# A change to a kernel

A Trainium2 kernel in raw Bass. Each change is traced through the code before it is run; then its result is given, and at the end why.

## The inputs

The reference program's inputs, by name, type and shape:

~~~text
L0_attn_x: float32 [2, 1024, 512]
L0_attn_log_decay: float32 [16]
L0_attn_Wq: float32 [512, 512]
L0_attn_Wk: float32 [512, 512]
L0_attn_Wv: float32 [512, 512]
L0_attn_Wo: float32 [512, 512]
L0_attn_Wg1: float32 [512, 32]
L0_attn_Wg2: float32 [32, 512]
L0_attn_norm_w: float32 [512]
L0_ffn_W1: float32 [2048, 512]
L0_ffn_W2: float32 [512, 2048]
L0_ffn_W3: float32 [2048, 512]
L1_attn_z: float32 [4, 512, 512]
L1_attn_W_bc: float32 [128, 512]
L1_attn_W_dt: float32 [512, 64]
L1_attn_b_dt: float32 [512]
L1_attn_A_log: float32 [512, 32]
L1_attn_D_param: float32 [512]
L1_ffn_w_gate_up: float32 [4096, 512]
L1_ffn_w_down: float32 [512, 2048]
~~~

## The kernel

This version passes the check below. Parts that the changes do not touch are left out, as marked.

~~~python
from contextlib import ExitStack
import concourse.bass as bass
from concourse import mybir
F32 = mybir.dt.float32
F32R = mybir.dt.float32r
BF16 = mybir.dt.bfloat16
I32 = mybir.dt.int32
ALU = mybir.AluOpType
ACT = mybir.ActivationFunctionType
P = 128
D = 512
KD = D // P
BATCH, SEQ = 2, 1024
TOK = BATCH * SEQ
TT = 512
NT = TOK // TT
TILES_PER_SEQ = SEQ // TT
HID = 2048
NH, HD = 16, 32
HPT = P // HD
CH = 128
CPT = TT // CH
# ... lines 23 to 25 left out
LOG_EXP = "natural_log_exp_and_others"
HC = 2
NC = HID // P
# ... lines 29 to 38 stand in the diff
    def sb(self, name, shape, dt=F32):
        return self.ctx.enter_context(self.nc.sbuf_tensor(name, shape, dt))
    def ps(self, name, shape, dt=F32):
        return self.ctx.enter_context(self.nc.psum_tensor(name, shape, dt))
    def sem(self, name):
        return self.nc.alloc_semaphore(name)
def tok(t):
    return slice(t * TT, (t + 1) * TT)
def three_passes(pe, out, w_hi, w_lo, x_hi, x_lo, first, last):
# ... lines 48 to 57 stand in the diff
        small = p.sb("attn_small", [P, NH + KD + KD + 1])
        ldt, ldf, nw = small[:, 0:NH], small[:, NH:NH + KD], small[:, NH + KD:NH + 2 * KD]
        wg1 = p.sb("wg1", [P, KD, HD])
        wg2 = p.sb("wg2", [P, D])
        dmask = p.sb("decay_st", [P, HPT, KD, CH])
        qdec = p.sb("q_decay", [P, KD, CH])
        kdec = p.sb("k_decay", [P, D])
        cdec = p.sb("chunk_decay", [P, KD])
        xh = p.sb("attn_x_hi", [P, KD, TT], F32R)
        xl = p.sb("attn_x_lo", [P, KD, TT], F32R)
        qT = p.sb("qT", [P, KD, TT])
        kT = p.sb("kT", [P, KD, TT])
        v = p.sb("v", [P, CPT, D])
        kd = p.sb("k_decayed", [P, CPT, D])
        qd = p.sb("q_decayed", [P, KD, TT])
        live = p.sb("state_live", [P, NT], I32)
        sig = p.sb("gate_tanh_or_og", [P, KD, TT])
# ... lines 75 to 83 stand in the diff
        o_ps = p.ps("o_ps", [P, KD, CH])
        u_ps = p.ps("u_ps", [P, KD, HD])
        proj = p.ps("proj", [P, 2, TT])
        g1_ps = o_ps[:, :, :].rearrange("p m c -> p (m c)")
        s_sm, s_early, s_const, s_aw = p.sem("attn_small_in"), p.sem("const_early_in"), p.sem("const_in"), [p.sem(f"attn_w{i}_in") for i in range(4)]
        s_x = [p.sem(f"x_in{t}") for t in range(NT)]
        s_wh, s_wl = p.sem("attn_w_hi_ready"), p.sem("attn_w_lo_ready")
        s_w2, s_bf, s_had, s_w2h = (p.sem(n) for n in ("w2_in", "butterflies", "w2_transformed", "w2h_stored"))
        s_dexp, s_dm = p.sem("decay_exp"), p.sem("decay_masked")
        s_xh, s_xl = p.sem("attn_xh"), p.sem("attn_xl")
        s_pj = p.sem("proj_done")
        s_at, s_dt = p.sem("proj_taken_by_act"), p.sem("proj_taken_by_dve")
        s_g1p, s_g1 = p.sem("g1_product"), p.sem("g1_ready")
        s_qd = p.sem("qd_ready")
        s_sc, s_pr = p.sem("scores_done"), p.sem("probs_ready")
# ... lines 99 to 104 stand in the diff
        s_x0 = [p.sem(f"x_in0_piece{k}") for k in range(KD)]
        s_w0 = [p.sem(f"attn_w0_in_piece{k}") for k in range(KD)]
        p_xh, p_xl, p_wh, p_wl, p_sq = (p.sem(f"attn_{n}_piece") for n in ("xh", "xl", "w_hi", "w_lo", "squares"))
        def by_piece(k, whole, count, piece):
            return (whole, count) if k == KD - 1 else (piece, k + 1)
        FIRST = (["q"] * KD + ["had0"] * 2 + ["k"] * KD + ["v"] * CPT + ["gate"] * KD + ["had1"] * 2
                 + ["kT"] * CPT)
        SECOND = (["q"] * KD + ["had0"] * 2 + ["norm"] * KD + ["k"] * KD + ["v"] * CPT + ["gate"] * KD
                  + ["had1"] * 2 + ["kT"] * CPT + ["wo"] * KD)
# ... lines 114 to 126 left out
        class Round:
            def __init__(self, t):
                self.t, self.prev, self.items = t, t - 1, PER_ROUND[t]
                self.first, self.tail, self.norms_x = t == 0, t == NT, self.items is NEXT
                self.base = sum(len(items) for items in PER_ROUND[:t])
            def at(self, name, m=0):
                return self.base + [i for i, n in enumerate(self.items) if n == name][m]
            def done(self, name, m=0):
                return self.at(name, m) + 1
            def bank(self, name, m=0):
                return proj[:, self.at(name, m) % 2]
# ... lines 138 to 143 stand in the diff
                def load_x(t):
                    sp.dma_start(x[:, :, t * TT:(t + 1) * TT], x_dram[:, :, t * TT:(t + 1) * TT]).then_inc(s_x[t], 16)
                def load_slice(j):
                    sp.dma_start(had[0][:, :, :].rearrange("p c d -> p (c d)"), w2n[:, j, :]).then_inc(s_w2, 16)
                def load_w(i):
# ... lines 149 to 155 stand in the diff
                    sp.dma_start(x[:, k, 0:TT], x_dram[:, k, 0:TT]).then_inc(s_x0[k], 16)
                    sp.dma_start(raws[0][:, k, :], aw_d[0][:, k, :]).then_inc(s_w0[k], 16)
# ... lines 158 to 164 stand in the diff
                sp.dma_start(wg2[:, :], wg2_d).then_inc(s_sm, 16)
# ... lines 166 to 183 stand in the diff
                    t = rd.t
                    def bank(name, m=0):
                        g = rd.at(name, m)
# ... lines 187 to 189 left out
                    def project(name, w, m, hi, lo, ready=None):
                        out = bank(name, m)
                        for k in range(KD):
                            if ready is not None:
                                for sem, value in ready(k):
                                    pe.wait_ge(sem, value)
# ... lines 196 to 198 left out
                        mm.then_inc(s_pj, 1)
                    def mean_parts():
                        out = bank("mp")
                        pe.wait_ge(*ROUNDS[rd.prev].out("wo", KD - 1))
# ... lines 203 to 205 left out
                        mm.then_inc(s_pj, 1)
                    def square_parts():
# ... lines 208 to 212 left out
                        mm.then_inc(s_pj, 1)
                    def sum_of_parts(name, parts):
                        out = bank(name)
                        pe.wait_ge(*rd.out(parts))
                        pe.matmul(out, const[:, C_SUM:C_SUM + P], part[:, :]).then_inc(s_pj, 1)
                    def norms():
                        if not rd.tail:
                            pe.wait_ge(s_sq, t)
                        for m in range(KD):
                            if rd.tail:
                                pe.wait_ge(*by_piece(m, s_sq, NT, p_sq))
                            pe.matmul(bank("norm", m), const[:, C_HEAD:C_HEAD + P], sq[:, m, :]).then_inc(s_pj, 1)
# ... lines 225 to 227 left out
                    def transform(i):
                        pe.wait_ge(s_bf, BF * (2 * t + i) + BF)
                        for half in range(2):
                            out = bank(f"had{i}", half)
                            rows = had[0][:, half * (NC // 2):(half + 1) * (NC // 2), :]
                            pe.matmul(out, const[:, C_HAD:C_HAD + P],
                                      rows.rearrange("p c d -> p (c d)")).then_inc(s_pj, 1)
# ... lines 235 to 266 left out
                    def state_update(c):
                        pe.wait_ge(*rd.out("kT", c))
# ... lines 269 to 296 left out
                    if rd.first:
                        pe.wait_ge(s_const, 16)
# ... lines 299 to 312 left out
                    for c in range(CPT):
# ... lines 314 to 318 left out
                        mm.then_inc(s_pj, 1)
                    pe.wait_ge(s_g1, t + 1)
                    for m in range(KD):
                        pe.matmul(bank("gate", m), wg2[:, m * P:(m + 1) * P], part[:, :]).then_inc(s_pj, 1)
                    transform(1)
                    for c in range(CPT):
# ... lines 325 to 328 left out
                        mm.then_inc(s_pj, 1)
# ... lines 330 to 338 left out
                for rd in ROUNDS:
                    body(rd)
            @block.scalar
            def _(act):
                def weight_high(i):
                    act.wait_ge(s_aw[i], 16)
                    act.copy(aw_hi[:, i], raws[i % 2][:, :, :]).then_inc(s_wh, 1)
# ... lines 346 to 352 stand in the diff
                    act.wait_ge(s_kd, 16)
                    act.activation(kdec[:, :], kdec[:, :], ACT.Exp,
                                   scale=const[:, C_REV:C_REV + 1]).then_inc(s_dexp, 1)
# ... lines 356 to 362 stand in the diff
                    def take(name, out, f, scale=1.0, ms=range(KD)):
# ... lines 364 to 369 stand in the diff
                    def squares_of_x(ks):
                        for k in ks:
                            if k == KD - 1:
# ... lines 373 to 375 left out
                            if k == 0 and t > 2:
                                act.wait_ge(s_ln, KD * (t - 2))
                            act.activation(lsq[:, k], x[:, k, tok(t - 2)], ACT.Square).then_inc(s_lq, 1)
                    def head_rstd():
                        act.preload_act_table_set(LOG_EXP)
                        eps = const[:, C_EPS:C_EPS + 1]
                        for m in range(KD):
                            act.wait_ge(s_pj, rd.done("norm", m))
                            act.activation(sq[:, m], rd.bank("norm", m), ACT.Ln, bias=eps).then_inc(s_at, 1)
                        if rd.norms_x:
                            act.wait_ge(s_pj, rd.done("vb"))
                            act.activation(lsq[:, 0], rd.bank("vb"), ACT.Ln, bias=eps).then_inc(s_at, 1)
                        for m in range(KD):
                            act.wait_ge(*rd.out("norm", m))
                            act.activation(sq[:, m], sq[:, m], ACT.Exp, scale=-0.5).then_inc(s_sd, 1)
                        if rd.norms_x:
                            act.wait_ge(*rd.out("vb"))
                            act.activation(lsq[:, 0], lsq[:, 0], ACT.Exp, scale=-0.5).then_inc(s_lr, 1)
                    def high_of_normed():
                        act.wait_ge(s_pj, rd.base if rd.tail else rd.done("v", CPT - 1))
                        for k in range(KD):
                            act.wait_ge(s_on, KD * rd.prev + k + 2)
                            act.copy(onh[:, k], on[:, k]).then_inc(s_oh, 1)
                    def take_transformed(i):
                        for half in range(2):
                            act.wait_ge(s_pj, rd.done(f"had{i}", half))
                            act.mul(had[1][:, half * (NC // 2):(half + 1) * (NC // 2), :],
                                    rd.bank(f"had{i}", half).rearrange("p (c d) -> p c d", c=NC // 2),
# ... lines 404 to 409 stand in the diff
                            act.wait_ge(s_x0[k], 16)
                            act.copy(xh[:, k], x[:, k, 0:TT]).then_inc(by_piece(k, s_xh, 1, p_xh)[0], 1)
                            act.wait_ge(s_w0[k], 16)
                            act.copy(aw_hi[:, 0, k], raws[0][:, k]).then_inc(by_piece(k, s_wh, 1, p_wh)[0], 1)
# ... lines 414 to 422 stand in the diff
                        take_parts("mp")
                    if rd.tail:
                        for k in range(KD):
                            act.activation(sq[:, k], og[:, k], ACT.Square, scale=0.5).then_inc(by_piece(k, s_sq, NT, p_sq)[0], 1)
# ... lines 427 to 429 left out
                    if not rd.first:
                        act.activation(sq[:, :, :], og[:, :, :], ACT.Square, scale=0.5).then_inc(s_sq, 1)
# ... lines 432 to 434 left out
                    take("q", qT, ACT.Silu, ms=range(2, 3))
                    if rd.norms_x:
                        squares_of_x(range(2, KD))
                    take("q", qT, ACT.Silu, ms=range(3, KD))
                    take_transformed(0)
                    if rd.norms_x:
                        take_parts("vp")
                    if rd.first:
# ... lines 443 to 449 stand in the diff
                    act.copy(part[:, :], g1_ps).then_inc(s_g1, 1)
                    take("v", v, ACT.Silu, ms=range(1))
                    if rd.first:
                        decays_of_heads(HEADS[5:])
                    take("v", v, ACT.Silu, ms=range(1, KD))
                    if not rd.first:
                        act.wait_ge(s_on, KD * t + 1)
                    take("gate", sig, ACT.Tanh, 0.5)
                    if not rd.first:
                        high_of_normed()
                    else:
# ... lines 461 to 471 stand in the diff
                        pool.wait_ge(s_w2h, 16 * j)
                    for s in range(STAGES):
                        h = 1 << s
                        src = had[s % 2][:, :, :].rearrange("p (g two h) d -> p g two (h d)", two=2, h=h)
                        dst = had[(s + 1) % 2][:, :, :].rearrange("p (g two h) d -> p g two (h d)", two=2, h=h)
# ... lines 477 to 479 left out
                        pool.tensor_tensor(dst[:, :, 1], src[:, :, 0], src[:, :, 1], ALU.subtract).then_inc(s_bf, 1)
                for rd in ROUNDS[:NT]:
                    if not rd.first:
                        pool.wait_ge(s_xh, rd.t + 1)
# ... lines 484 to 491 stand in the diff
                dve.memset(st[:, :, :], 0.0).then_inc(s_zero, 1)
                dve.memset(live[:, :], -1).then_inc(s_zero, 1)
# ... lines 494 to 496 left out
                for k in range(KD):
                    dve.wait_ge(*by_piece(k, s_xh, 1, p_xh))
                    dve.tensor_tensor(xl[:, k], x[:, k, 0:TT], xh[:, k].bitcast(F32), ALU.subtract)\
                       .then_inc(by_piece(k, s_xl, 1, p_xl)[0], 1)
                    dve.wait_ge(*by_piece(k, s_wh, 1, p_wh))
                    dve.tensor_tensor(aw_lo[:, 0, k], raws[0][:, k], aw_hi[:, 0, k].bitcast(F32), ALU.subtract)\
                       .then_inc(by_piece(k, s_wl, 1, p_wl)[0], 1)
                for i in range(1, 4):
                    dve.wait_ge(s_wh, i + 1)
                    dve.tensor_tensor(aw_lo[:, i], raws[i % 2][:, :, :], aw_hi[:, i].bitcast(F32), ALU.subtract).then_inc(s_wl, 1)
# ... lines 507 to 513 stand in the diff
                dve.tensor_scalar(nw, nw, 0.5, None, ALU.mult).then_inc(s_dm, 1)
                dve.wait_ge(s_dm, 2)
                dve.wait_ge(s_wl, 4)
                dve.wait_ge(s_zero, 2 + BATCH)
                def body(rd):
                    t = rd.t
                    def norm_heads():
                        dve.wait_ge(s_og, CPT * t)
                        for m in range(KD):
                            dve.wait_ge(s_sd, KD * rd.prev + m + 1)
                            dve.scalar_tensor_tensor(out=on[:, m], in0=og[:, m, :], scalar=nw[:, m:m + 1],
                                                     in1=sq[:, m], op0=ALU.mult, op1=ALU.mult).then_inc(s_on, 1)
                    def centre_x():
                        dve.wait_ge(s_pj, rd.done("mb"))
# ... lines 528 to 531 left out
                    def scale_x():
                        dve.wait_ge(s_lr, t - 1)
                        for k in range(KD):
                            xt = x[:, k, tok(t - 2)]
                            dve.tensor_tensor(xt, xt, lsq[:, 0], ALU.mult).then_inc(s_ln, 1)
                    def low_of_normed():
                        for k in range(KD):
                            dve.wait_ge(s_oh, KD * rd.prev + k + 1)
                            dve.tensor_tensor(onl[:, k], on[:, k], onh[:, k].bitcast(F32), ALU.subtract).then_inc(s_ol, 1)
                    def add_outputs():
                        for m in range(KD):
                            dve.wait_ge(s_pj, rd.done("wo", m))
# ... lines 544 to 559 left out
                    dve.tensor_tensor(st[:, :, :].rearrange("p m c -> p (m c)").bitcast(I32),
                                      st[:, :, :].rearrange("p m c -> p (m c)").bitcast(I32),
                                      live[:, t:t + 1].to_broadcast([P, KD * HD]),
                                      ALU.bitwise_and).then_inc(s_st, 1)
                    if not rd.first:
                        norm_heads()
                    if rd.norms_x:
                        scale_x()
                    if not rd.first:
                        low_of_normed()
                    for c in range(CPT):
                        dve.wait_ge(s_pj, rd.done("kT", c))
                        dve.tensor_tensor(kd[:, c, :], rd.bank("kT", c), kdec[:, :], ALU.mult)\
                           .then_inc(s_dt, 1)
                    if not rd.first:
                        add_outputs()
                    dve.wait_ge(*rd.out("gate", KD - 1))
                    dve.wait_ge(s_st, (CPT + 1) * t + 1)
                    for c in range(CPT):
                        n = CPT * t + c
                        for j in range(HPT):
                            dve.wait_ge(s_sc, HPT * n + j + 1)
                            dve.tensor_tensor(pr[:, j], scores[:, j], dmask[:, j], ALU.mult).then_inc(s_pr, 1)
# ... lines 583 to 615 left out
NORM_AFTER_SCAN = NORM_BEFORE_FFN[NT:]
NORM_BEFORE_SCAN = (2, 3, 5, 6)
NORM_AT_END = (8, 10, 12, 13)
SPLIT_TICK = (FIRST_TICK, 36, 167, 282, 374, 467, 547, 664)
RANK_TICK = (115, 220, 322, 412)
DT_TICK = ((118, 127, 130, 133), (223, 226, 229, 232), (325, 328, 331, 334), (415, 418, 421, 424))
# ... lines 622 to 629 stand in the diff
    return {tick: (t, m) for t, row in enumerate(ticks) for m, tick in enumerate(row)}
def stretch(start, width):
    return [start + k // width for k in range(KD)]
# ... lines 633 to 682 left out
def spread_turn(s):
    quad, j = divmod(s, JB)
# ... lines 685 to 692 stand in the diff
    ND, NU, NB, NH, NC_, NR, LAG = 2, 2, 2, 6, 7, 6, 5
    W13, W2 = 3, 4
    with ExitStack() as ctx:
# ... lines 696 to 701 left out
        xh = p.sb("x_hi", [P, 2, KD, TT], F32R)
# ... lines 703 to 710 left out
        pre = p.sb("w_presplit", [P, 3, TT])
# ... lines 712 to 740 left out
        s_const, s_a, s_cm, s_keep = (p.sem(n) for n in ("scan_const_in", "a_ready", "sum_weights_ready", "keep_ready"))
        s_g, s_u, s_th, s_sg, s_h, s_hh, s_hl, s_y, s_bank = (p.sem(n) for n in (
            "gate_done", "up_done", "tanh_done", "silu_done", "h_done", "h_hi", "h_lo", "y_done", "bank_taken"))
        s_raw13 = [p.sem(f"raw13_in{b}") for b in range(2)]
        s_raw2 = [p.sem(f"raw2_in{b}") for b in range(2)]
        s_hi13, s_lo13, s_hi2, s_lo2 = (p.sem(n) for n in ("w13_hi", "w13_lo", "w2_hi", "w2_lo"))
        s_st13 = [p.sem(f"w13_stored{b}") for b in range(W13)]
        s_st2 = [p.sem(f"w2_stored{b}") for b in range(W2)]
        s_in13 = [p.sem(f"w13_in{b}") for b in range(W13)]
        s_in2 = [p.sem(f"w2_in{b}") for b in range(W2)]
        s_bl, s_bh, s_bo, s_bs = (p.sem(f"presplit_{n}") for n in ("in", "hi", "lo", "stored"))
        s_m, s_c, s_q, s_v, s_r, s_x, s_xh, s_xl, s_out = (p.sem(f"norm_{n}") for n in (
            "mean", "centred", "squares", "var", "rstd", "x", "x_hi", "x_lo", "out"))
        s_mp, s_vp = p.sem("norm_mean_parts"), p.sem("norm_var_parts")
        s_rm, s_bc, s_dt, s_ab, s_ex, s_so, s_de, s_du, s_p0, s_p1, s_p2, s_p3 = (p.sem(f"prep_{n}") for n in (
            "rank_mm", "states_mm", "dt_mm", "abs", "exp", "soft", "delta", "du", "high", "rest", "mid", "low"))
        s_wr, s_ds = p.sem("parts_stored"), p.sem("delta_stored")
        s_dr = [p.sem(f"delta_on_states{b}_in") for b in range(NR // 2)]
        s_ld = [p.sem(f"stack_in{b}") for b in range(2)]
        s_uu, s_da, s_db, s_hs, s_hc, s_ys, s_yo, s_ca, s_us, s_dp = (p.sem(f"scan_{n}") for n in (
# ... lines 761 to 771 left out
        with nc.Block() as block:
            @block.sync
            def _(sp):
                def constants():
                    for place_, source in ((sel[:, :, :], sel_d), (ysel[:, :, :], ysel_d), (bsel[:, :], bsel_d),
                                           (wall[:, :, :], wall_d), (wdt[:, :], wdt_d), (feat[:, 0:2 * KD], fp_d),
                                           (a[:, :], al_d)):
                        sp.dma_start(place_, source).then_inc(s_const, 16)
                def raw13_load(idx):
                    if idx >= 2:
                        sp.wait_ge(s_lo13, idx - 1)
                    sp.dma_start(raw13[idx % 2], w13a[:, idx]).then_inc(s_raw13[idx % 2], 16)
                def raw2_load(idx):
                    if idx >= 2:
                        sp.wait_ge(s_lo2, idx - 1)
                    sp.dma_start(raw2[idx % 2], w2a[:, idx]).then_inc(s_raw2[idx % 2], 16)
                def w13_store(idx):
                    sp.wait_ge(s_lo13, idx + 1)
                    sp.dma_start(w13x[0, idx], w13[:, idx % W13].bitcast(F32)).then_inc(s_st13[idx % W13], 16)
                def w2_store(idx):
                    sp.wait_ge(s_lo2, idx + 1)
# ... lines 793 to 801 stand in the diff
                    return layer, c
                def w13_load(idx):
                    sp.wait_ge(s_u, idx - W13 + 1)
                    layer, c = split_stored(s_st13, W13, idx)
                    sp.dma_start(w13[:, idx % W13].bitcast(F32), w13x[layer, c]).then_inc(s_in13[idx % W13], 16)
# ... lines 807 to 822 stand in the diff
                    sp.dma_start(delta_d[n].rearrange("d j t -> j d t"), delta_of(t)[:, m]).then_inc(s_ds, 16)
                def parts_store(t, m):
                    n = KD * t + m
# ... lines 826 to 835 left out
                def delta_load(pair):
# ... lines 837 to 841 left out
                    sp.dma_start(dring[:, s % NR:s % NR + 2].rearrange("p j t -> p (j t)"),
                                 rows.unsqueeze(0).to_broadcast([NS, QD, 2 * TT])).then_inc(s_dr[pair % (NR // 2)], 16)
                def tile_out(e):
                    t = NORM_TILE[e]
                    for k in range(KD):
                        sp.wait_ge(s_x, KD * e + k + 1)
                        sp.dma_start(out[:, k, tok(t)], x[:, k, tok(t)]).then_inc(s_out, 16)
# ... lines 849 to 889 left out
                sp.wait_ge(s_out, 16 * NT * KD)
            @block.tensor
            def _(pe):
# ... lines 893 to 914 left out
                def down(unit, m, c):
# ... lines 916 to 924 left out
                    ms = slice(m * P, (m + 1) * P)
# ... lines 926 to 1035 left out
            def _(act):
# ... lines 1037 to 1131 left out
                def decay(s):
# ... lines 1133 to 1137 left out
                    act.activation(da[:, s % ND], dring[:, s % NR], ACT.Exp,
                                   scale=a[:, column(s):column(s) + 1]).then_inc(s_da, 1)
# ... lines 1140 to 1204 left out
            def _(dve):
# ... lines 1206 to 1232 left out
                def scale(e, k):
# ... lines 1234 to 1241 left out
                def step_input(t, m):
                    dve.wait_ge(s_de, KD * t + m + 1)
                    dve.tensor_tensor(soft_of(t)[:, m], delta_of(t)[:, m], x[:, m, tok(t)], ALU.mult).then_inc(s_du, 1)
# ... lines 1245 to 1253 left out
                def scan(s):
# ... lines 1255 to 1261 left out
                    if s >= NH:
                        dve.wait_ge(s_hc, s - NH + 1)
                        if keeps(s - NH):
                            dve.wait_ge(s_ca, pairs_kept(s - NH))
# ... lines 1266 to 1284 left out
                for tick in range(FIRST_TICK, LAST_TICK):
# ... lines 1286 to 1306 left out
                    if tick == 30:
                        dve.wait_ge(s_const, 112)
                        dve.tensor_scalar(keep, dskip, 1.0, None, ALU.add).then_inc(s_keep, 1)
            @block.gpsimd
            def _(pool):
                def w13_low(idx):
# ... lines 1313 to 1315 left out
                    pool.tensor_tensor(w13[:, idx % W13, 1], raw13[idx % 2], w13[:, idx % W13, 0].bitcast(F32),
                                       ALU.subtract).then_inc(s_lo13, 1)
                def w2_low(idx):
                    pool.wait_ge(s_hi2, idx + 1)
                    pool.tensor_tensor(w2[:, idx % W2, 1], raw2[idx % 2], w2[:, idx % W2, 0].bitcast(F32),
                                       ALU.subtract).then_inc(s_lo2, 1)
                def pre_low(i):
                    pool.wait_ge(s_bh, i + 1)
                    pool.tensor_tensor(pre[:, 2].bitcast(F32R), pre[:, 0], pre[:, 1], ALU.subtract).then_inc(s_bo, 1)
                def h_low(idx):
                    pool.wait_ge(s_hh, idx + 1)
                    pool.tensor_tensor(hl[:, idx % 4], sg[:, idx % 4], hh[:, idx % 4].bitcast(F32),
                                       ALU.subtract).then_inc(s_hl, 1)
                def x_low(f, k):
                    pool.wait_ge(s_xh, KD * f + k + 1)
                    if f == 1 and k == 0:
                        pool.wait_ge(s_xl, KD)
                    pool.tensor_tensor(xl[:, f % 2, k], x[:, k, tok(f % NT)],
                                       xh[:, f % 2, k].bitcast(F32), ALU.subtract).then_inc(s_xl, 1)
                def part_rest(t, m):
                    rest = soft_of(t)[:, m]
                    pool.wait_ge(s_p0, KD * t + m + 1)
                    pool.tensor_tensor(rest, rest, parts[:, 0], ALU.subtract).then_inc(s_p1, 1)
                def part_low(t, m):
                    pool.wait_ge(s_p2, KD * t + m + 1)
                    pool.tensor_tensor(parts[:, 2], soft_of(t)[:, m], parts[:, 1], ALU.subtract).then_inc(s_p3, 1)
# ... lines 1342 to 1357 left out
                for tick in range(FIRST_TICK, LAST_TICK):
# ... lines 1359 to 1374 left out
                    if (tick + 10) % 6 == 0 and 3 <= (tick + 10) // 6 < NC:
                        w13_low((tick + 10) // 6)
                    if (tick - 2) % 6 == 0 and 0 <= (tick - 2) // 6 < NC:
                        w2_low((tick - 2) // 6)
                    if tick - 3 in PARTS_AT:
                        part_rest(*PARTS_AT[tick - 3])
                    if tick - 6 in PARTS_AT:
# ... lines 1382 to 1395 stand in the diff
    import concourse.bacc as bacc
    from concourse.bass_utils import run_bass_kernel_spmd
    def rows(w):
        return np.ascontiguousarray(w.reshape(w.shape[0] // P, P, w.shape[1]).transpose(1, 0, 2))
    def chunked(w1t, w3t):
        both = np.stack([rows(w1t), rows(w3t)], axis=1).reshape(P, 2, KD, NC, P)
        return np.ascontiguousarray(both.transpose(0, 3, 1, 2, 4)).reshape(P, NC, 2, D)
# ... lines 1403 to 1419 stand in the diff
    sel = np.zeros((3, 32, QB, P), ml_dtypes.bfloat16)
    ysel = np.zeros((P, QB, 32), f)
    for r in range(QB):
        sel[:, r * QD + pd, r, i] = 1
        ysel[i, r, r * QD + pd] = 1
    dd = (np.arange(KD)[:, None, None] * P + np.arange(JB)[None, None, :] * 32
          + np.arange(QB)[None, :, None] * QD).reshape(-1)
    a_log = n["L1_attn_A_log"][dd[None, :] + pd[:, None], pn[:, None]]
    ld = n["L0_attn_log_decay"]
    bsel = np.zeros((P, P), f)
    bsel[RK + pn, i] = 1
# ... lines 1431 to 1436 stand in the diff
        "attn_w": np.stack([rows(n[f"L0_attn_{w}"]) for w in ("Wq", "Wk", "Wv", "Wo")]),
        "ld_tok": np.ascontiguousarray(np.broadcast_to(ld, (P, NH))),
        "ld_feat": np.ascontiguousarray(np.repeat(ld, HD).reshape(KD, P).T),
        "ld_cols": np.ascontiguousarray(np.broadcast_to(np.repeat(ld, HD), (P, D))),
        "wg1": rows(n["L0_attn_Wg1"]),
        "wg2": np.tile(n["L0_attn_Wg2"], (KD, 1)),
        "norm_w": np.ascontiguousarray(n["L0_attn_norm_w"].reshape(KD, P).T),
        "w13a": chunked(n["L0_ffn_W1"].T, n["L0_ffn_W3"].T),
# ... lines 1445 to 1462 left out
~~~

## The check

Each version is built for the chip and then run in the instruction-level simulator with its race detector on. The run must end, and the outputs must be finite and agree with the reference within bounds. A version can fail by a data race, a semaphore race, a deadlock, NaN or inf, wrong values, a read of memory that it has not written, or a refusal by the build. The simulator fills memory that was never written with NaN and refuses most reads of bytes that still belong to an earlier tile.

## Change 1, to the kernel above

~~~diff
--- before.py
+++ after.py
@@ -29,10 +29,13 @@
 UNITS = NC // HC
 SW = 64
 NSL = D // SW
-C_DIFF, C_POS, C_REV, C_EPS = 0, P, 2 * P, 2 * P + 1
-C_EARLY = C_EPS + 1
-C_ID, C_HEAD, C_HAD, C_MASK, C_SUM = (C_EARLY + i * P for i in range(5))
-CW = C_SUM + P
+E_DIFF, E_POS, E_MASK = 0, P, 2 * P
+EW = 3 * P
+C_ID, C_HEAD, C_HAD, C_SUM = (i * P for i in range(4))
+C_REV = 4 * P
+C_EPS = C_REV + 1
+CW = C_EPS + 1
+SLOTS = 3
 class Prog:
     def __init__(self, nc, ctx):
         self.nc, self.ctx = nc, ctx
@@ -48,10 +51,12 @@
     pe.matmul(out, w_hi, x_hi, start=first, stop=False)
     pe.matmul(out, w_hi, x_lo, start=False, stop=False)
     return pe.matmul(out, w_lo, x_hi, start=False, stop=last)
-def attention_phase(nc, x, cn, x_dram, aw_d, ld_tok, ld_feat, ld_cols, wg1_d, wg2_d, nw_d, w2n, w2h):
+def attention_phase(nc, x, en, cn, w13b, w13x, x_dram, aw_d, ld_tok, ld_feat, ld_cols, wg1_d, wg2_d, nw_d, w2n, w2h):
     with ExitStack() as ctx:
         p = Prog(nc, ctx)
         const = p.sb("const", [P, CW])
+        pre = p.sb("w_presplit_hi_lo", [P, SLOTS, 2, TT])
+        early = pre[:, SLOTS - 1].rearrange("p a t -> p (a t)")
         aw_hi = p.sb("attn_w_hi", [P, 4, KD, D], F32R)
         aw_lo = p.sb("attn_w_lo", [P, 4, KD, D], F32R)
         had = [p.sb("had_a", [P, NC, SW]), p.sb("had_b", [P, NC, SW])]
@@ -75,9 +80,9 @@
         pr = p.sb("probs", [P, HPT, KD, CH])
         part = p.sb("partial_sums", [P, TT])
         st = p.sb("state", [P, KD, HD])
-        lsq = p.sb("squares_or_rstd", [P, KD, TT])
         sq = pr[:, :, :, :].rearrange("p a b c -> p a (b c)")
         og, on = sig, sq
+        lsq = kd
         raws = [kd, pr[:, :, :, :].rearrange("p a b c -> p a (b c)")]
         onh, onl = xh, xl
         scores = p.ps("scores", [P, HPT, KD, CH])
@@ -99,6 +104,8 @@
         s_o, s_og = p.sem("o_done"), p.sem("og_ready")
         s_u, s_st = (p.sem(n) for n in ("update_done", "state_ready"))
         s_sq, s_sd, s_on = (p.sem(n) for n in ("squares", "head_rstd_ready", "on_ready"))
+        s_bl, s_bs = ([p.sem(f"attn_presplit_{n}{b}") for b in range(SLOTS)] for n in ("in", "stored"))
+        s_bh, s_bo = p.sem("attn_presplit_hi"), p.sem("attn_presplit_lo")
         s_zero, s_kd = p.sem("attn_cleared"), p.sem("k_decay_in")
         s_lc, s_lq, s_lr, s_ln = (p.sem(f"attn_norm_{n}") for n in ("centred", "squares", "rstd", "x"))
         s_oh, s_ol = p.sem("on_hi"), p.sem("on_lo")
@@ -138,6 +145,15 @@
             def out(self, name, m=0):
                 return taken(self.at(name, m))
         ROUNDS = [Round(t) for t in range(NT + 1)]
+        BLOCKS = 2 * NC
+        def group(n):
+            return range(SLOTS * n, min(SLOTS * n + SLOTS, BLOCKS))
+        def beside_chunks(t):
+            return group(3 * t - 2)
+        def beside_k(t):
+            return group(3 * t - 1)
+        def beside_outputs(t):
+            return group(3 * t)
         with nc.Block() as block:
             @block.sync
             def _(sp):
@@ -149,7 +165,7 @@
                     if i >= 2:
                         sp.wait_ge(s_wl, i - 1)
                     sp.dma_start(raws[i % 2][:, :, :], aw_d[i]).then_inc(s_aw[i], 16)
-                sp.dma_start(const[:, 0:C_EARLY], cn[:, 0:C_EARLY]).then_inc(s_early, 16)
+                sp.dma_start(early[:, 0:EW], en).then_inc(s_early, 16)
                 sp.dma_start(ldt, ld_tok).then_inc(s_early, 16)
                 sp.dma_start(ldf, ld_feat).then_inc(s_early, 16)
                 for k in range(KD):
@@ -158,7 +174,7 @@
                 load_slice(0)
                 load_w(1)
                 sp.dma_start(kdec[:, :], ld_cols).then_inc(s_kd, 16)
-                sp.dma_start(const[:, C_EARLY:CW], cn[:, C_EARLY:CW]).then_inc(s_const, 16)
+                sp.dma_start(const[:, :], cn).then_inc(s_const, 16)
                 load_w(2)
                 sp.dma_start(nw, nw_d).then_inc(s_sm, 16)
                 sp.dma_start(wg1[:, :, :], wg1_d).then_inc(s_sm, 16)
@@ -166,18 +182,41 @@
                 load_w(3)
                 for t in range(1, NT):
                     load_x(t)
+                def store_slice(j):
+                    sp.wait_ge(s_had, 2 * j + 2)
+                    sp.dma_start(w2h[:, :, j * SW:(j + 1) * SW], had[1][:, :, :]).then_inc(s_w2h, 16)
+                def load_blocks(blocks):
+                    for i in blocks:
+                        if i >= SLOTS:
+                            sp.wait_ge(s_bs[i % SLOTS], 16 * (i // SLOTS))
+                        elif i == SLOTS - 1:
+                            sp.wait_ge(s_dm, 1)
+                        sp.dma_start(pre[:, i % SLOTS, 1], w13b[:, i // 2, i % 2]).then_inc(s_bl[i % SLOTS], 16)
+                def store_blocks(blocks):
+                    for i in blocks:
+                        sp.wait_ge(s_bo, i + 1)
+                        sp.dma_start(w13x[1, i // 2, :, :, i % 2], pre[:, i % SLOTS]).then_inc(s_bs[i % SLOTS], 16)
                 for rd in ROUNDS[:NT]:
-                    for i in range(2):
-                        j = 2 * rd.t + i
-                        if i:
-                            sp.wait_ge(s_pj, rd.done("had0", 1))
-                        elif not rd.first:
-                            sp.wait_ge(s_pj, ROUNDS[rd.prev].done("had1", 1))
-                        if j:
-                            load_slice(j)
-                        sp.wait_ge(s_had, 2 * j + 2)
-                        sp.dma_start(w2h[:, :, j * SW:(j + 1) * SW], had[1][:, :, :]).then_inc(s_w2h, 16)
+                    t = rd.t
+                    if not rd.first:
+                        store_blocks(beside_chunks(t))
+                        load_blocks(beside_k(t))
+                    sp.wait_ge(s_pj, rd.done("had0", 1))
+                    load_slice(2 * t + 1)
+                    store_slice(2 * t)
+                    if not rd.first:
+                        store_blocks(beside_k(t))
+                    load_blocks(beside_outputs(t))
+                    sp.wait_ge(s_pj, rd.done("had1", 1))
+                    if t + 1 < NT:
+                        load_slice(2 * t + 2)
+                    store_slice(2 * t + 1)
+                    store_blocks(beside_outputs(t))
+                    load_blocks(beside_chunks(t + 1))
+                store_blocks(beside_chunks(NT))
                 sp.wait_ge(s_w2h, 16 * NSL)
+                for b in range(SLOTS):
+                    sp.wait_ge(s_bs[b], 16 * len(range(b, BLOCKS, SLOTS)))
             @block.tensor
             def _(pe):
                 def body(rd):
@@ -346,7 +385,7 @@
                 def decays_of_features():
                     act.wait_ge(s_early, 48)
                     for m in range(KD):
-                        act.activation(qdec[:, m, :], const[:, C_POS:C_POS + P], ACT.Exp,
+                        act.activation(qdec[:, m, :], early[:, E_POS:E_POS + P], ACT.Exp,
                                        scale=ldf[:, m:m + 1]).then_inc(s_dexp, 1)
                     act.activation(cdec[:, :], ldf, ACT.Exp, scale=float(CH)).then_inc(s_dexp, 1)
                 def decays_of_columns():
@@ -356,7 +395,7 @@
                 def decays_of_heads(heads):
                     for j, m in heads:
                         h = m * HPT + j
-                        act.activation(dmask[:, j, m, :], const[:, C_DIFF:C_DIFF + P], ACT.Exp,
+                        act.activation(dmask[:, j, m, :], early[:, E_DIFF:E_DIFF + P], ACT.Exp,
                                        scale=ldt[:, h:h + 1]).then_inc(s_dexp, 1)
                 def body(rd):
                     t = rd.t
@@ -364,6 +403,10 @@
                         for m in ms:
                             act.wait_ge(s_pj, rd.done(name, m))
                             act.activation(out[:, m, :], rd.bank(name, m), f, scale=scale).then_inc(s_at, 1)
+                    def blocks_high(blocks):
+                        for i in blocks:
+                            act.wait_ge(s_bl[i % SLOTS], 16 * (i // SLOTS + 1))
+                            act.copy(pre[:, i % SLOTS, 0].bitcast(F32R), pre[:, i % SLOTS, 1]).then_inc(s_bh, 1)
                     def take_parts(name):
                         act.wait_ge(s_pj, rd.done(name))
                         act.mul(part[:, :], rd.bank(name), float(HD) / D).then_inc(s_at, 1)
@@ -404,6 +447,11 @@
                                     float(HID) ** -0.5).then_inc(s_at, 1)
                             act.wait_ge(*rd.out(f"had{i}", half))
                             act.sem_inc(s_had, 1)
+                    if not rd.first and not rd.tail:
+                        act.wait_ge(s_pj, rd.base)
+                        act.copy(xh[:, :, :], x[:, :, tok(t)]).then_inc(s_xh, 1)
+                    if not rd.first:
+                        blocks_high(beside_chunks(t))
                     if rd.first:
                         decays_of_features()
                         for k in range(KD):
@@ -414,9 +462,6 @@
                         decays_of_heads(HEADS[:5])
                         weight_high(1)
                         decays_of_columns()
-                    elif not rd.tail:
-                        act.wait_ge(s_pj, rd.base)
-                        act.copy(xh[:, :, :], x[:, :, tok(t)]).then_inc(s_xh, 1)
                     if not rd.first:
                         act.wait_ge(s_og, CPT * t)
                     if rd.norms_x:
@@ -443,7 +488,10 @@
                         weight_high(2)
                     else:
                         head_rstd()
-                    take("k", kT, ACT.Silu)
+                    for m in range(KD):
+                        take("k", kT, ACT.Silu, ms=range(m, m + 1))
+                        if not rd.first:
+                            blocks_high(beside_k(t)[m:m + 1])
                     if rd.first:
                         weight_high(3)
                     act.wait_ge(s_g1p, t + 1)
@@ -461,11 +509,17 @@
                         for i in range(1, NT):
                             act.wait_ge(s_x[i], 16)
                     take_transformed(1)
+                    blocks_high(beside_outputs(t))
                 HEADS = [(j, m) for j in range(HPT) for m in range(KD)]
                 for rd in ROUNDS:
                     body(rd)
             @block.gpsimd
             def _(pool):
+                def blocks_low(blocks):
+                    for i in blocks:
+                        pool.wait_ge(s_bh, i + 1)
+                        raw = pre[:, i % SLOTS, 1]
+                        pool.tensor_tensor(raw.bitcast(F32R), raw, pre[:, i % SLOTS, 0], ALU.subtract).then_inc(s_bo, 1)
                 def butterflies(j):
                     pool.wait_ge(s_w2, 16 * j + 16)
                     if j:
@@ -484,8 +538,13 @@
                         for k in range(KD):
                             pool.tensor_tensor(xl[:, k], x[:, k, tok(rd.t)], xh[:, k].bitcast(F32),
                                                ALU.subtract).then_inc(s_xl, 1)
+                        blocks_low(beside_chunks(rd.t))
                     butterflies(2 * rd.t)
+                    if not rd.first:
+                        blocks_low(beside_k(rd.t))
                     butterflies(2 * rd.t + 1)
+                    blocks_low(beside_outputs(rd.t))
+                blocks_low(beside_chunks(NT))
             @block.vector
             def _(dve):
                 dve.sem_inc(s_on, 1)
@@ -507,7 +566,7 @@
                 dve.wait_ge(s_dexp, HPT * KD + KD + 2)
                 dve.tensor_tensor(dmask[:, :, :, :].rearrange("p a b c -> p (a b) c"),
                                   dmask[:, :, :, :].rearrange("p a b c -> p (a b) c"),
-                                  const[:, C_MASK:C_MASK + P].unsqueeze(1).to_broadcast([P, NH, CH]),
+                                  early[:, E_MASK:E_MASK + P].unsqueeze(1).to_broadcast([P, NH, CH]),
                                   ALU.mult).then_inc(s_dm, 1)
                 dve.wait_ge(s_dm, 1)
                 dve.wait_ge(s_sm, 48)
@@ -622,8 +681,7 @@
 STATES_TICK = ((121, 124), (235, 238), (337, 340), (427, 430))
 SOFT_TICK = (((119, (0,)), (135, (1, 2, 3))), ((234, (0, 1, 2, 3)),), ((336, (0, 1, 2, 3)),), ((426, (0, 1, 2, 3)),))
 PARTS_TICK = ((121, 139, 147, 155), (239, 247, 255, 263), (341, 349, 357, 365), (428, 436, 444, 452))
-PRE_BLOCKS = 3 * NC
-PRE_TICK = tuple(97 + 57 * i // 10 for i in range(PRE_BLOCKS))
+PRE_TICK = tuple(8 + 22 * i for i in range(NC))
 def at_tick(ticks):
     return {tick: i for i, tick in enumerate(ticks)}
 def at_tick_by_m(ticks):
@@ -685,8 +743,7 @@
     if j == BY_POOL:
         return JB * quad - 3 if quad else 0
     return JB * quad + 2 + j - (quad == STEPS // JB - 1)
-def trunk_phase(nc, x, w13a, w2a, w13b, w2b, sel_d, ysel_d, bsel_d, wall_d, wdt_d, fp_d, al_d, out):
-    w13x = nc.dram_tensor("w13_split", (2, NC, P, 2, 2, KD * P), F32, kind="Internal").ap()
+def trunk_phase(nc, x, w13a, w2a, w13x, w2b, sel_d, ysel_d, bsel_d, wall_d, wdt_d, fp_d, al_d, out):
     w2x = nc.dram_tensor("w2_split", (2, NC, P, 2, D), F32, kind="Internal").ap()
     parts_d = nc.dram_tensor("delta_x_parts", (NO, P, 3, TT), BF16, kind="Internal").ap()
     delta_d = nc.dram_tensor("delta", (NO, QB * QD, JB, TT), F32, kind="Internal").ap()
@@ -793,9 +850,7 @@
                     sp.dma_start(w2x[0, idx], w2[:, idx % W2].bitcast(F32)).then_inc(s_st2[idx % W2], 16)
                 def split_stored(sems, ring, idx):
                     layer, c = divmod(idx // NC // NT * NC + idx % NC, NC)
-                    if layer:
-                        sp.wait_ge(s_bs, 16 * PRE_BLOCKS)
-                    elif idx < 2 * NC:
+                    if not layer and idx < 2 * NC:
                         sp.wait_ge(sems[c % ring], 16 * (c // ring + 1))
                     if idx - ring < NC:
                         sp.wait_ge(sems[idx % ring], 16 * ((idx - ring) // ring + 1))
@@ -807,16 +862,16 @@
                 def w2_load(idx):
                     sp.wait_ge(s_y, KD * (idx // HC - 1))
                     layer, c = split_stored(s_st2, W2, idx)
+                    if layer:
+                        sp.wait_ge(s_bs, 16 * NC)
                     sp.dma_start(w2[:, idx % W2].bitcast(F32), w2x[layer, c]).then_inc(s_in2[idx % W2], 16)
-                def pre_load(i):
-                    c, b = divmod(i, 3)
-                    if i:
-                        sp.wait_ge(s_bo, i)
-                    sp.dma_start(pre[:, 0], w13b[:, c, b] if b < 2 else w2b[:, c]).then_inc(s_bl, 16)
-                def pre_store(i):
-                    c, b = divmod(i, 3)
-                    sp.wait_ge(s_bo, i + 1)
-                    sp.dma_start(w13x[1, c, :, :, b] if b < 2 else w2x[1, c], pre[:, 1:3]).then_inc(s_bs, 16)
+                def pre_load(c):
+                    if c:
+                        sp.wait_ge(s_bo, c)
+                    sp.dma_start(pre[:, 0], w2b[:, c]).then_inc(s_bl, 16)
+                def pre_store(c):
+                    sp.wait_ge(s_bo, c + 1)
+                    sp.dma_start(w2x[1, c], pre[:, 1:3]).then_inc(s_bs, 16)
                 def delta_store(t, m):
                     n = KD * t + m
                     sp.wait_ge(s_de, n + 1)
@@ -1382,14 +1437,15 @@
                         part_low(*PARTS_AT[tick - 6])
                     if tick - 4 in PRE_AT:
                         pre_low(PRE_AT[tick - 4])
-def program(nc, x_d, cn, w2n, aw, ld_tok, ld_feat, ld_cols, wg1_d, wg2_d, nw_d, w13a, sel_d, ysel_d, bsel_d,
+def program(nc, x_d, en, cn, w2n, aw, ld_tok, ld_feat, ld_cols, wg1_d, wg2_d, nw_d, w13a, sel_d, ysel_d, bsel_d,
             wall_d, wdt_d, fp_d, al_d, w13b, w2b, out):
+    w13x = nc.dram_tensor("w13_split", (2, NC, P, 2, 2, KD * P), F32, kind="Internal").ap()
     w2h = nc.dram_tensor("w2_hadamard", (P, HID // P, D), F32, kind="Internal").ap()
     with ExitStack() as ctx:
         p = Prog(nc, ctx)
         x = p.sb("x", [P, KD, TOK])
-        attention_phase(nc, x, cn, x_d, aw, ld_tok, ld_feat, ld_cols, wg1_d, wg2_d, nw_d, w2n, w2h)
-        trunk_phase(nc, x, w13a, w2h, w13b, w2b, sel_d, ysel_d, bsel_d, wall_d, wdt_d, fp_d, al_d, out)
+        attention_phase(nc, x, en, cn, w13b, w13x, x_d, aw, ld_tok, ld_feat, ld_cols, wg1_d, wg2_d, nw_d, w2n, w2h)
+        trunk_phase(nc, x, w13a, w2h, w13x, w2b, sel_d, ysel_d, bsel_d, wall_d, wdt_d, fp_d, al_d, out)
 def kernel(**inputs):
     import ml_dtypes
     import numpy as np
@@ -1403,17 +1459,17 @@
     n = {k: np.asarray(v) for k, v in inputs.items()}
     f = np.float32
     i = np.arange(P)
-    const = np.zeros((P, CW), f)
+    const, early = np.zeros((P, CW), f), np.zeros((P, EW), f)
     const[:, C_ID:C_ID + P] = np.eye(P)
     const[:, C_HEAD:C_HEAD + P] = (i[:, None] // HD == i[None] // HD) / HD
     had = np.ones((1, 1))
     while len(had) < P:
         had = np.block([[had, had], [had, -had]])
     const[:, C_HAD:C_HAD + P] = had
-    const[:, C_DIFF:C_DIFF + P] = np.maximum(i[None] - i[:, None], 0)
-    const[:, C_MASK:C_MASK + P] = i[None] >= i[:, None]
+    early[:, E_DIFF:E_DIFF + P] = np.maximum(i[None] - i[:, None], 0)
+    early[:, E_MASK:E_MASK + P] = i[None] >= i[:, None]
     const[:, C_SUM:C_SUM + P] = 1.0 / HD
-    const[:, C_POS:C_POS + P] = i[None] + 1
+    early[:, E_POS:E_POS + P] = i[None] + 1
     const[:, C_REV] = CH - 1 - i
     const[:, C_EPS] = EPS
     pn, pd = i // QD, i % QD
@@ -1431,6 +1487,7 @@
     bsel[RK + NS + pn, i] = 1
     arrays = {
         "x_t": rows(n["L0_attn_x"].reshape(TOK, D).T),
+        "const_early": early,
         "const": const,
         "w2a_t": np.ascontiguousarray(rows(n["L0_ffn_W2"].T).reshape(P, NC, NSL, SW).transpose(0, 2, 1, 3))
         .reshape(P, NSL, NC * SW),
~~~

### Trace

1. Hunks in order.
 - Constants: `const` is cut into `early` (DIFF, POS, MASK; 384 columns) and `const` (ID, HEAD, HAD, SUM, REV, EPS; `CW` = 514). `SLOTS` = 3.
 - Signature; new `pre` [P,3,2,512]; `early` is a view of `pre` slot 2.
 - `lsq` loses its own tensor and becomes `kd`.
 - New semaphores `s_bl[3]`, `s_bs[3]`, `s_bh`, `s_bo`.
 - Group helpers over 32 blocks.
 - SP: loads of `early` and `const`; new round loop with block loads and stores to `w13x[1]`.
 - ACT: `early` operands in two decay functions; `blocks_high`; the `xh` copy restated; `take("k")` split per m.
 - GpSimd: `blocks_low` in three places and once after the rounds.
 - DVE: mask read from `early`.
 - Trunk: `PRE_TICK` for 16 blocks, `w13x` passed in, the `s_bs` wait moved to `w2_load`, pre_load and pre_store for `w2b` only.
 - Host: two constant arrays, `const_early`.

2. Space. Bytes per partition: const 2056, pre 12288, aw_hi and aw_lo 65536, had 8192, small 100, wg1 512, wg2 2048, dmask 8192, qdec 2048, kdec 2048, cdec 16; xh, xl, qT, kT, v, kd, qd 57344; live 16, sig 8192, pr 8192, part 2048, st 512, and outer x 32768. The sum is 212108. The Trainium skill's SBUF page gives about 208 KiB usable. It fits with about 700 bytes left, and only `const`, `small`, `cdec` and `live` have odd sizes, so rounding costs little.

3. `early` inside `pre`. The load is `early[:, 0:EW]`, landing in `pre[:,2,0,0:384]`. Does block 2 overwrite it too soon? SP runs `elif i == SLOTS - 1: sp.wait_ge(s_dm, 1)` before loading block 2. ACT's copy into `pre[:,2,0]` waits for that load. The first `s_dm` increment is on the DVE mask multiply, which waited for `s_dexp` >= 22, all ACT decay reads. The overlay is ordered at both ends.

4. Moved reads of constants: who writes each, under which semaphore?
 - `early` POS and DIFF: ACT has `act.wait_ge(s_early, 48)` in `decays_of_features`, called first. Good.
 - MASK on DVE: reached through `s_dexp`. Good.
 - C_EPS: read in `head_rstd`, after `s_pj` values from PE, whose first round has `pe.wait_ge(s_const, 16)`. Good.
 - C_REV: `act.activation(kdec[:, :], kdec[:, :], ACT.Exp, scale=const[:, C_REV:C_REV + 1])`. Before the change C_REV = 256 lay below `C_EARLY`, so it arrived with `s_early`. Now C_REV = 512 lies in `const`, whose only load is `sp.dma_start(const[:, :], cn).then_inc(s_const, 16)`.

5. Does ACT wait for `s_const` before that read? `decays_of_columns` holds one wait, `act.wait_ge(s_kd, 16)`. ACT in round 0 runs: `decays_of_features` (s_early), the four pieces (s_x0[k], s_w0[k]), `decays_of_heads(HEADS[:5])`, `weight_high(1)` (s_aw[1]), `decays_of_columns()`. The new blocks in front are guarded by `not rd.first`. All these lines are visible and none waits for `s_const` or for a value of `s_pj`, so the PE wait gives no indirect order.

6. Could `s_kd` stand in? SP issues load_w(1), then `kdec`, then `const`. The `const` load comes after the one waited on, so the completion of `kdec` says nothing of it. The DMA page adds that completion is not FIFO per issuing engine, and that only the full count of a DMA means its data has landed. `const` is 514*4*128 = 263168 bytes, most of a microsecond of transfer plus fixed cost behind `kdec`. ACT's read of `const[:, 512]` is therefore unordered with the DMA write of those bytes, on every schedule. If it is early in fact, the scale is unwritten; the missing order is there whichever happens.

7. `lsq = kd`. ACT squares in round t >= 2 overwrite what PE's `state_update` read in round t-1. The printed ACT order puts `take_parts("mp")` before the squares of x that are shown, and it waits for an `s_pj` of round t, issued by PE after round t-1. PE matmuls complete in order, so the old reads are done. In the other direction, DVE's kd writes follow `scale_x` on the DVE queue and wait for `s_pj` of `kT`, later than PE's reads of the squares. The first part of `squares_of_x` stands in lines left out; nothing printed speaks against it.

8. Block pipeline. Groups: round 0 outputs 0-2; chunks(1) 3-5; round 1 k 6-8, outputs 9-11; chunks(2) 12-14; and so on to outputs(3) 27-29 and chunks(4) 30-31. Trip 0: SP loads 0-2, ACT copies them after `take_transformed(1)`, GpSimd subtracts, SP stores after `s_bo` 1..3, then loads 3-5 with `s_bs[0..2]` >= 16. Middle, block 13: slot 1, load waits `s_bs[1]` >= 64, after stores 1,4,7,10. ACT waits `s_bl[1]` >= 80, five loads. Last, block 31: slot 1, copied in the tail round by `blocks_high(beside_chunks(4))`, lowered after the rounds, stored by `store_blocks(beside_chunks(NT))`. The final counts are 11, 11 and 10 stores. No cycle: each SP store awaits ACT and GpSimd work whose loads came earlier.

9. Shapes: `w13x[1, c, :, :, b]` is [128,2,512], as is `pre[:, slot]`. The GpSimd operands are all in SBUF. One slot has one load in flight per `s_bl`, so no shared count is ambiguous.

10. Trunk: `w13x[1]` is complete because SP waits for every `s_bs[b]` before the attention block ends. `w2_load` with layer 1 waits for 16*16 = 256, the total of 16 stores. `PRE_TICK` runs 8 to 338; most of the tick lines that use it are left out.

11. Weighing. Slots, counts, space and the `kd` alias hold in the printed lines. The read of C_REV on ACT has lost its ordering with the load that writes it, early in round 0, before any other suspect place. The race detector should report an unordered DMA write and ACT read of `const`; NaN or an unwritten read is the second way it might be reported. The forecast is a data race.

Verdict before the run: it fails with a data race (chance of passing: 4 in 100).

### Result

The version failed with a data race.

~~~text
RaceCondition: Single-core race (core 0)
READ(const) without proper synchronization with prior op WRITE(const) that updates const_in to 16, but this READ only waited on const_in >= 0. The prior op is SDMA packets on HWDGE queue of SP (qSPDynamicHW) engines 0,1,2,3,4,5,6,7,8,9,10,11,12,13,14,15 (#14 on engine 0).
Prior Instruction I-66 :  SP DMACopy out=[dt.float32@const_set:[[514, 128], [1, 514]]] in=[dt.float32@in_const_set:[[514, 128], [1, 514]]] queue=qSPDynamicHW mode=Copy oob_is_err=True cce_op=AluOpType.bypass single_packet=False ant_dge_precooked=True  update:S[const_in]+=16
Current Instruction I-2507 : ACT Activation wait:S[k_decay_in]>=16 out=[dt.float32@k_decay_set:[[512, 128], [1, 512]]] in=[dt.float32@k_decay_set:[[512, 128], [1, 512]], 0, dt.float32@const_set+512:[[514, 128], [1, 1]], 0] func=ActivationFunctionType.Exp  update:S[decay_exp]++1
~~~

## Trying a fix

Steps 4 to 6 found this fault. I-2507 is the `kdec` Exp in `decays_of_columns`, with `k_decay_in` >= 16 as its only wait; its scale, `const_set+512`, is C_REV, written by I-66, which raises `const_in` to 16. The repair has to supply that wait on ACT.

~~~diff
--- before.py
+++ after.py
@@ -391,4 +391,5 @@
                 def decays_of_columns():
                     act.wait_ge(s_kd, 16)
+                    act.wait_ge(s_const, 16)
                     act.activation(kdec[:, :], kdec[:, :], ACT.Exp,
                                    scale=const[:, C_REV:C_REV + 1]).then_inc(s_dexp, 1)
~~~

ACT now waits for the full count of the `const` load before reading column 512. SP issues that load before `load_w(2)`, whose wait on `s_wl` is at most 1 and needs only the first weight, so no cycle arises. No count or byte changes. C_EPS reads are covered as well. The remaining risk is a second fault the race hid, in the block pipeline, the `kd` alias or the left-out trunk lines. Chance of passing: 77 in 100.

The patched version failed with a data race.

~~~text
RaceCondition: Single-core race (core 0)
WRITE(k_decayed) without proper synchronization with prior op READ(k_decayed) which is DVE instruction #127, but this WRITE is only synchronized with DVE instructions through #123.
Prior Instruction I-3372 : DVE TensorTensor out=[dt.float32@x_set+6144:[[8192, 128], [1, 512]]] in=[dt.float32@x_set+6144:[[8192, 128], [1, 512]], dt.float32@k_decayed_set:[[2048, 128], [1, 512]]] op=AluOpType.mult  update:S[attn_norm_x]++1
Current Instruction I-3382 : DVE TensorTensor wait:S[proj_done]>=85 out=[dt.float32@k_decayed_set:[[2048, 128], [1, 512]]] in=[dt.float32@proj_set:[[1024, 128], [1, 512]], dt.float32@k_decay_set:[[512, 128], [1, 512]]] op=AluOpType.mult  update:S[proj_taken_by_dve]++1
~~~

### A second try, on top of the first

The `const` race is gone; a fault it hid now shows. I-3372 is the k = 3 multiply of `scale_x` in round 2: `x_set+6144` is 3 * 2048 plus tile 0, and its other input is `lsq[:, 0]`. Change 1's `lsq = kd` puts that in `k_decayed`. I-3382 writes `kd[:, 0]` from `kT`. Its `proj_done` >= 85 orders PE, not DVE's multiplies, the last of which is #127, while the order reaches only #123. Step 7 took DVE's queue order for enough. The repair has to wait for the multiplies' own semaphore `attn_norm_x`. They add KD per round from round 2, so the count after round t is KD * (t - 1), in line with ACT's `act.wait_ge(s_ln, KD * (t - 2))` one round later. One wait before the `kT` loop covers every `kd` write and keeps the alias.

~~~diff
--- before.py
+++ after.py
@@ -628,4 +628,6 @@
                     if not rd.first:
                         low_of_normed()
+                    if rd.norms_x:
+                        dve.wait_ge(s_ln, KD * (t - 1))
                     for c in range(CPT):
                         dve.wait_ge(s_pj, rd.done("kT", c))
~~~

The four multiplies stand earlier on the same queue and wait on nothing after the new line, so the wait can be met: 4 in round 2, 8 in round 3. Later increments come after the wait, so no semaphore race arises. Other users of the alias are ordered through PE counts and the existing ACT wait. The left-out first lines of `squares_of_x` and the left-out trunk ticks could still hide a fault. Chance of passing: 80 in 100.

The patched version passed the check.

The run confirms that both faults are gone; the patched version was not run on a chip. Both waits supply the missing order: the `kdec` Exp now awaits the whole `const` load, and DVE's `kT` products await `scale_x`. "covers every `kd` write" is false: it covers DVE's products, while ACT's Square writes use their own wait. The counts "4 in round 2, 8 in round 3" lean on `PER_ROUND`, which is left out.

## Why change 1 failed

A read must be ordered after the load that writes its bytes; that load's full count gives the order, and the count of a load issued earlier does not. The rule comes from the first message and the code. Before the change, C_REV was 256, below `C_EARLY` = 258, so the `s_early` wait that ACT had already made covered it.

The second message gives the other rule: a place on DVE's queue does not order a write after an earlier DVE read of the same bytes; a wait on the increment of that read, or of a later DVE compute instruction, does. Before the change `lsq` had a tensor of its own, so the products written to `kd` never touched what `scale_x` read.

A chip is exposed to the first fault too. The Trainium skill's DMA page lets only a load's full semaphore count prove its data landed, and the `const` load is issued after the `kdec` load that ACT waits for. If ACT reads first, `kdec` gets a wrong scale; whether a given run loses is not shown. For the second fault the messages show only that the check asks for a semaphore; whether a chip would ever let that write overtake the earlier read on the same queue is not shown.

The trace in hindsight. The forecast was right. Steps 4 to 6 decided it, and the first message confirms them. The byte sum of 212108 and the block counts 11, 11 and 10 recount correctly.

Step 7 is false where it clears the `kd` writes because they "follow `scale_x` on the DVE queue". The check objected to that very pair once the first race was gone, so step 11's "the `kd` alias hold" falls with it. The pass of the patched version, with a wait on `s_ln` there, bears out the rest of the alias as checked, along with the block pipeline and the trunk ticks that step 10 could not see.

To carry over. When a constants tensor is split over two loads, list every column with each engine that reads it, and check that the reader has waited, itself or through another engine's wait, for the full count of the load that now carries the column. When one tensor becomes an alias of another, check that every read under either name is ordered before each later write under the other, on the same engine too.
